# A change to a kernel

A Trainium2 kernel in Tile for eight cores. Each change is traced through the code before it is run; then its result is given, and at the end why.

## The inputs

From the reference program:

~~~python
kernel_name = 'mk_sandwich_d1_jaxref_r8_e312d3'
~~~

The reference program's inputs, by name, type and shape, before any split over the cores:

~~~text
L0_attn_x: bfloat16 [16, 256, 128]
L0_attn_W_qkv: bfloat16 [128, 384]
L0_attn_b_qkv: bfloat16 [384]
L0_attn_W_out: bfloat16 [128, 128]
L0_attn_b_out: bfloat16 [128]
L0_ffn_Wfc_s: bfloat16 [128, 512]
L0_ffn_bfc_s: bfloat16 [512]
L0_ffn_Wproj_s: bfloat16 [512, 128]
L0_ffn_bproj_s: bfloat16 [128]
L0_ffn_Wr: bfloat16 [128, 8]
L0_ffn_Wfc: bfloat16 [8, 128, 512]
L0_ffn_bfc: bfloat16 [8, 512]
L0_ffn_Wproj: bfloat16 [8, 512, 128]
L0_ffn_bproj: bfloat16 [8, 128]
~~~

## The kernel

This version passes the check below. Parts that the changes do not touch are left out, as marked.

~~~python
import math
import concourse.bass as bass
import concourse.tile as tile
from concourse import mybir
from concourse.kernels.custom_comms.operand import get_peer_info
from concourse.libnrt import PhysicalAddress, logical_to_physical_core_id
F32 = mybir.dt.float32
F16 = mybir.dt.float16
BF16 = mybir.dt.bfloat16
U32 = mybir.dt.uint32
ALU = mybir.AluOpType
ACT = mybir.ActivationFunctionType
P = 128
D = 128
NB = 2
NT = 4
H = 16
NE = 8
C = 4
HID = C * P
SCALE = 8 ** -0.5
CH = 64
EPS_HI = 134 * 2.0 ** -27
def input_shard_spec():
    return {"L0_attn_x": (("core_a", "core_b", "hbm"), None, None)}
def kernel(tc, ins, outs):
    nc = tc.nc
    out = outs[0]
    x = ins["L0_attn_x"]
    with (
        tc.sbuf_pool(name="const", bufs=1) as cp,
        tc.sbuf_pool(name="wts", bufs=1) as wp,
        tc.sbuf_pool(name="act", bufs=1) as ap,
        tc.sbuf_pool(name="work", bufs=3) as wk,
        tc.psum_pool(name="ph", bufs=2) as ph,
        tc.psum_pool(name="pa", bufs=2) as pa,
        tc.psum_pool(name="py", bufs=2) as py,
    ):
        nc.scalar.preload_act_table_set("natural_log_exp_and_others")
        x_sb = ap.tile([P, NB, 2, D], BF16, name="x_sb")
        xr = x[:, :, :].rearrange("b (p j) d -> b p j d", j=2)
        wqkv = wp.tile([P, 3 * D], BF16, name="wqkv")
        brow = wp.tile([P, 3 * D], BF16, name="brow")
        borow = wp.tile([P, D], BF16, name="borow")
        nc.sync.dma_start(out=x_sb[:, 0, :, :], in_=xr[0])
        nc.scalar.dma_start(out=wqkv[:], in_=ins["L0_attn_W_qkv"][:, :])
        nc.sync.dma_start(out=x_sb[:, 1, :, :], in_=xr[1])
        def zero(t, eng=None):
            (eng or nc.vector).memset(t.bitcast(F32), 0.0)
        onesr = cp.tile([P, P], F16, name="onesr")
# ... lines 51 to 53 left out
        epsd = cp.tile([P, H * 2], BF16, name="epsd")
# ... lines 55 to 57 left out
        ident = cp.tile([P, P], F16, name="ident")
        zero(ident[:])
        zero(brow[:])
        hblk = cp.tile([P, H], F32, name="hblk")
        nc.vector.memset(hblk[:], 1.0)
        mask01 = cp.tile([P, CH], F16, name="mask01")
        nc.vector.memset(mask01[:], 1.0)
        negm = cp.tile([P, 8, CH], BF16, name="negm")
        zero(negm[:])
        zero(borow[:])
        zrow = cp.tile([1, HID], BF16, name="zrow")
        zero(zrow[:])
        nc.scalar.dma_start(out=brow[0:1, :], in_=ins["L0_attn_b_qkv"][None, :])
        wout = wp.tile([P, D], BF16, name="wout")
        nc.sync.dma_start(out=wout[:], in_=ins["L0_attn_W_out"][:, :])
        nc.sync.dma_start(out=borow[0:1, :], in_=ins["L0_attn_b_out"][None, :])
        wrr = wp.tile([P, 2, NE], BF16, name="wrr")
        nc.sync.dma_start(out=wrr[:, 0, :], in_=ins["L0_ffn_Wr"][:, :])
        nc.sync.dma_start(out=wrr[:, 1, :], in_=ins["L0_ffn_Wr"][P - 1:P, :].broadcast_to([P, NE]))
        wraw = wp.tile([P, 9, HID], BF16, name="wraw")
        wlast = wp.tile([P, 9, HID], BF16, name="wlast")
        wfc = [wp.tile([P, HID], F16, name=f"wfc{e}") for e in range(9)]
        wpj = wp.tile([P, 9, C, D], BF16, name="wpj")
        bpj = wp.tile([P, D], BF16, name="bpj")
        zero(bpj[:])
        L = P - 1
# ... lines 84 to 100 left out
        epsc = cp.tile([P, 1], F32, name="epsc")
        nc.vector.memset(epsc[:], 1e-5)
        lnc = cp.tile([P, 1], F32, name="lnc")
# ... lines 104 to 116 left out
        hsel = cp.tile([P, 4], F32, name="hsel")
        identb = cp.tile([P, P], BF16, name="identb")
        vflat = [ap.tile([P, 2 * H * 2 * 9], F16, name=f"vblk{b}") for b in range(NB)]
# ... lines 120 to 124 left out
        iota8 = cp.tile([P, NE], F32, name="iota8")
        nc.gpsimd.iota(iota8[:], pattern=[[1, NE]], base=0, channel_multiplier=0,
                       allow_small_or_imprecise_dtypes=True)
        pm = cp.tile([P, 2, 2], F32, name="pm")
        nc.gpsimd.memset(pm[:, 0, :], 0.5)
        nc.gpsimd.memset(pm[:, 1, :], -0.5)
        neghalf = cp.tile([P, NT], F32, name="neghalf")
        nc.gpsimd.memset(neghalf[:], -0.5)
        gate = [ap.tile([P, 2, 9], F32, name=f"gate{b}") for b in range(NB)]
        gh = [ap.tile([P, 2, P], F16, name=f"gh{b}") for b in range(NB)]
# ... lines 135 to 137 left out
        def rsqrt_pool(dst, var):
            ve = wk.tile([P, 2], F32, name="ve")
            n = var.shape[1]
            nc.vector.tensor_scalar(out=ve[:, 0:n], in0=var, scalar1=1e-5, scalar2=None, op0=ALU.add)
            nc.gpsimd.tensor_tensor(out=dst, in0=ve[:, 0:n], in1=neghalf[:, 0:n], op=ALU.pow)
        def rsqrt_act(dst, var):
            n = var.shape[1]
            lnv = wk.tile([P, 2], F32, name="lnv")
            nc.scalar.activation(lnv[:, 0:n], var, ACT.Ln, bias=epsc[:])
            nc.scalar.activation(dst, lnv[:, 0:n], ACT.Exp, scale=-0.5)
        wqs = cp.tile([P, D], F16, name="wqs")
        bqs = cp.tile([P, D], F16, name="bqs")
        def scale_wq():
            nc.vector.tensor_scalar(out=wqs[:], in0=wqkv[:, 0:D], scalar1=SCALE, scalar2=None, op0=ALU.mult)
        def scale_bq():
            nc.vector.tensor_scalar(out=bqs[:], in0=brow[:, 0:D], scalar1=SCALE, scalar2=None, op0=ALU.mult)
        x1 = [[ap.tile([P, D], F32, name=f"x1_{b}{i}") for i in range(2)] for b in range(NB)]
        xf = [[ap.tile([P, D], F16, name=f"xf{b}{i}") for i in range(2)] for b in range(NB)]
        for b in range(NB):
            for i in range(2):
                nc.vector.memset(xf[b][i][:, D - 1:D], 1.0)
        xfT = [ap.tile([P, 2 * P], F16, name=f"xfT{b}") for b in range(NB)]
        acc = [[ap.tile([P, D], F32, name=f"acc{b}{i}") for i in range(2)] for b in range(NB)]
        out0 = ap.tile([P, 2, D], BF16, name="out0")
        out1 = ap.tile([P, 2, D], BF16, name="out1")
        wr = wp.tile([P, NE], F16, name="wr")
        S = [dict() for _ in range(NB)]
        def gather(cc, sem, dst, src):
            for arm in tc.SwitchCoreId([mybir.EngineType.Pool]):
                rank = arm.logical % 8
                first = arm.logical - rank
                at = [PhysicalAddress.from_phys(logical_to_physical_core_id(first + r, arm.node_id_4), node_id=arm.node_id_4)
                      for r in range(8)]
                if rank == 0:
                    cc.wait_entry_barrier(synchronizes=[dst[:]])
                    arrivals = sum(bin(get_peer_info(at[r], at[0]).peer_dma_mask).count("1") for r in range(1, 8))
                    cc.wait_inc(sem, arrivals, acquire=[dst[:]])
                else:
                    to = get_peer_info(at[rank], at[0])
                    cc.remote_dma(dst[:, rank, :], src, remote_sem=sem, pid=to.peer_pid, routing_id=to.peer_routing_id,
                                  dma_engine_mask=to.peer_dma_mask)
        hgs = {}
        ones2 = onesr[:].unsqueeze(1).broadcast_to([P, 2, P])
        def warm(n, pool, tag):
            w = pool.tile([P, 4, P], F32, name=tag)
            for _ in range(n):
                nc.tensor.matmul(w[:], lhsT=onesr[:], rhs=onesr[:].unsqueeze(1).broadcast_to([P, 4, P]), start=True, stop=True)
        def warm_s(b, n):
            for _ in range(n):
                nc.tensor.matmul(S[b]["ko"][:, 288:512], lhsT=onesr[:], rhs=ones2[:, :, 0:112], start=False, stop=True, skip_group_check=True)
        def warm_o(b, n):
            for _ in range(n):
                nc.tensor.matmul(S[b]["ko"][:, 0:256], lhsT=onesr[:], rhs=ones2, start=True, stop=True, skip_group_check=True)
        def ln1_bn(b, i):
            if i == 0:
                S[b]["mv"] = wk.tile([P, 2, 2], F32, name="mv")
                S[b]["rs"] = wk.tile([P, 2], F32, name="rs")
                S[b]["st1"] = [wk.tile([P, 6], F32, name="st", bufs=8) for _ in range(2)]
            nc.vector.bn_stats(out=S[b]["st1"][i][:], in_=x_sb[:, b, i, :])
        def ln1_fin(b):
            for i in range(2):
                nc.vector.bn_aggr(out=S[b]["mv"][:, i, :], in_=S[b]["st1"][i][:])
            rsqrt_act(S[b]["rs"][:], S[b]["mv"][:, :, 1])
        def ln1_apply(b):
            mv, rs = S[b]["mv"], S[b]["rs"]
            xn = wk.tile([P, 2, D], F16, name="xn", bufs=2)
            if b == 0:
                S[1]["tp2"] = S[0]["tp2"] = pa.tile([P, NB, 2, P], F16, name="a")
            tp = S[b]["tp2"][:, b, :, :]
            for i in range(2):
                nc.vector.tensor_scalar(out=xn[:, i, :], in0=x_sb[:, b, i, :], scalar1=mv[:, i, 0:1], scalar2=rs[:, i:i + 1],
                                        op0=ALU.subtract, op1=ALU.mult)
                nc.tensor.transpose(tp[:, i, :], xn[:, i, :], ident[:])
            S[b]["tp"] = tp
        def xnt(b, copy):
            xnT = wk.tile([P, 256], F16, name="xnT", bufs=2)
            copy(xnT[:].rearrange("k (p j) -> k j p", j=2), S[b]["tp"])
            S[b]["xnT"] = xnT
        def q_bias(b, q_ps, k_ps, one_bank):
            nc.tensor.matmul(k_ps, lhsT=brow[:, D:2 * D], rhs=ones2, start=True, stop=False, skip_group_check=True)
            nc.tensor.matmul(q_ps, lhsT=bqs[:], rhs=ones2, start=not one_bank, stop=False, skip_group_check=True)
            S[b]["qk"] = [q_ps, k_ps]
        def v_bias(b, v_ps):
            nc.tensor.matmul(v_ps[:], lhsT=onesr[:], rhs=brow[:, 2 * D:3 * D].unsqueeze(1).broadcast_to([P, 2, D]),
                             start=True, stop=False, skip_group_check=True)
            S[b]["v"] = v_ps
        def qk(b):
            xnT, qk_ps = S[b]["xnT"], S[b]["qk"]
            nc.tensor.matmul(qk_ps[0], lhsT=wqs[:], rhs=xnT[:], start=False, stop=True, skip_group_check=True)
            nc.tensor.matmul(qk_ps[1], lhsT=wqkv[:, D:2 * D], rhs=xnT[:], start=False, stop=True, skip_group_check=True)
        def expj(b, j):
            ee = wk.tile([P, 256], F16, name="eej", bufs=2)
            nc.scalar.activation(ee[:], S[b]["qk"][j], ACT.Exp)
            S[b].setdefault("ee", {})[j] = ee[:]
        def expf(b, both):
            ee = wk.tile([P, 2, 256], F16, name="ee", bufs=1)
            nc.scalar.activation(ee[:], both, ACT.Exp)
            S[b]["ee"] = [ee[:, j, :] for j in range(2)]
            S[b]["eef"] = ee[:]
        def vmm(b):
            xnT, v_ps = S[b]["xnT"], S[b]["v"]
            for i in range(2):
                nc.tensor.matmul(v_ps[:, i, :], lhsT=xnT[:, i * P:(i + 1) * P], rhs=wqkv[:, 2 * D:3 * D],
                                 start=False, stop=True, skip_group_check=True)
        def vev(b, c, copy):
            sl = slice(c * CH, (c + 1) * CH)
            copy(vblk[b][sl, :, :, c, 0:8], S[b]["v"][sl, :, :].rearrange("p i (h e) -> p i h e", h=H))
        def ee_min(ee):
            nc.vector.tensor_scalar(out=ee, in0=ee, scalar1=1.0, scalar2=1e-4, op0=ALU.min, op1=ALU.add)
        def feat(b, j):
            nm = "qk"[j] + "T"
            dst = ap.tile([P, 256], F16, name=f"{nm}{b}")
            S[b][nm] = dst
            nc.vector.scalar_tensor_tensor(out=dst[:], in0=S[b]["qk"][j], scalar=1.0001, in1=S[b]["ee"][j],
                                           op0=ALU.add, op1=ALU.max)
        def qx_new(b):
            S[b]["qx"] = ap.tile([P, 4, 256], F16, name=f"qx{b}")
        def qxa(b, j):
            nc.scalar.activation(S[b]["qx"][:, j, :], S[b]["qT"][:], ACT.Copy, scale=hsel[:, j:j + 1])
        def qxv(b, j, eng=None):
            (eng or nc.vector).tensor_scalar(out=S[b]["qx"][:, j, :], in0=S[b]["qT"][:], scalar1=hsel[:, j:j + 1], scalar2=None, op0=ALU.mult)
        def kt(b, pool, tag):
            ko = pool.tile([P, 512], F32, name=tag)
            S[b]["ko"] = ko
            S[b]["o"] = ko[:, 0:288].rearrange("p (h c e) -> p h c e", h=H, c=2)
            ktp = ko[:, 384:512].bitcast(F16).rearrange("p (i n) -> p i n", i=2)
            for i in range(2):
                nc.tensor.transpose(ktp[:, i, :], S[b]["kT"][:, i * P:(i + 1) * P], ident[:])
            S[b]["ktp"] = ktp
        def ktev(b):
            ktok = ap.tile([P, 2, P], F16, name=f"ktok{b}")
            nc.vector.tensor_copy(ktok[:], S[b]["ktp"])
            S[b]["ktok"] = ktok
        def sc_new(b):
            s0 = ph.tile([P, 2, 2, 4, CH], F32, name="h")
            s1 = ph.tile([P, 2, 2, 4, CH], F32, name="h")
            at = [s0[:, 0, :, :, :], s0[:, 1, :, :, :], s1[:, 0, :, :, :], s1[:, 1, :, :, :]]
            S[b]["s"] = {r: at[n] for n, r in enumerate(((0, 1, 2, 3), (1, 2, 3, 0))[b])}
            S[b]["PT"] = [wk.tile([P, 2, 4, CH], F16, name=f"PT{r}", bufs=2) for r in range(4)]
        def sc_mask(b, rs=(2, 3, 1)):
            for r in rs:
                nc.tensor.matmul(S[b]["s"][r], lhsT=identb[:], rhs=negm[:], start=True, stop=False, skip_group_check=True)
# ... lines 280 to 289 left out
        def relu_r(b, r):
            nc.scalar.activation(S[b]["PT"][r][:], S[b]["s"][r], ACT.Relu)
        def relu_i(b, r, i):
            nc.scalar.activation(S[b]["PT"][r][:, i, :, :], S[b]["s"][r][:, i, :, :], ACT.Relu)
        def maskv(b):
            nc.vector.tensor_tensor(out=S[b]["PT"][0][:], in0=S[b]["s"][0],
                                    in1=mask01[:].unsqueeze(1).unsqueeze(1).broadcast_to([P, 2, 4, CH]), op=ALU.mult)
        def states(b):
            ktok = S[b]["ktok"]
            st_ps = py.tile([P, 3, H, 9], F32, name="y")
            plan = [(0, 0, 0), (1, 0, 0), (2, 0, 0), (2, 1, 0), (1, 0, 1), (2, 0, 1)]
            for n, (g, i, c) in enumerate(plan):
                sl = slice(0, CH) if c == 0 else slice(0, P)
                nc.tensor.matmul(st_ps[:, g, :, :], lhsT=ktok[sl, i, :], rhs=vblk[b][sl, i, :, c, :],
                                 start=(n == 0), stop=(n == len(plan) - 1), skip_group_check=True)
            S[b]["st"] = st_ps
        def stm(b):
            t = wk.tile([P, 3, H, 9], F16, name="stm")
            nc.vector.tensor_tensor(out=t[:], in0=S[b]["st"][:],
                                    in1=hblk[:].unsqueeze(1).unsqueeze(3).broadcast_to([P, 3, H, 9]), op=ALU.mult)
            S[b]["stm"] = t
        def ao(b, groups):
            PT, o_ps = S[b]["PT"], S[b]["o"]
            for r in groups:
                for h in range(4):
                    for i in range(2):
                        nc.tensor.matmul(o_ps[i * CH:(i + 1) * CH, 4 * r + h, :, :], lhsT=PT[r][:, i, h, :],
                                         rhs=vblk[b][:, i, 4 * r + h, :, :], start=False, stop=False, skip_group_check=True)
        def ao_eps(b):
            nc.tensor.matmul(S[b]["o"][:, :, :, 8], lhsT=onesr[:], rhs=epsd[:].rearrange("p (h c) -> p h c", c=2), start=True,
                             stop=False, skip_group_check=True)
        def ao_states(b):
            qT, st, o_ps = S[b]["qT"], S[b]["stm"], S[b]["o"]
            for i in range(2):
                for c in range(2):
                    g = 2 * i + c
                    if g == 0:
                        continue
                    nc.tensor.matmul(o_ps[i * CH:(i + 1) * CH, :, c, :], lhsT=qT[:, g * CH:(g + 1) * CH], rhs=st[:, g - 1, :, :],
                                     start=False, stop=(c == 1), skip_group_check=True)
        def nrm1(b):
            S[b]["rec"] = wk.tile([P, H, 2], F32, name="rec")
            nc.vector.reciprocal(out=S[b]["rec"][:], in_=S[b]["o"][:, :, :, 8])
        def nrm2(b):
            o_sb = wk.tile([P, 2, H, 8], F16, name="o_sb")
            nc.vector.tensor_tensor(out=o_sb[:].rearrange("p c h e -> p h c e"), in0=S[b]["o"][:, :, :, 0:8],
                                    in1=S[b]["rec"][:].unsqueeze(3).broadcast_to([P, H, 2, 8]), op=ALU.mult)
            S[b]["osb"] = o_sb
        def tpo(b):
            o_sb = S[b]["osb"]
            tp = S[b]["ktp"]
            for c in range(2):
                nc.tensor.transpose(tp[:, c, :], o_sb[:, c, :, :].rearrange("p h e -> p (h e)"), ident[:])
            S[b]["tpo"] = tp
        def yp_bias(b):
            y_ps = pa.tile([P, 2, D], F32, name="a")
            nc.tensor.matmul(y_ps[:], lhsT=onesr[:], rhs=borow[:].unsqueeze(1).broadcast_to([P, 2, D]), start=True, stop=False,
                             skip_group_check=True)
            S[b]["yp"] = y_ps
        def ot(b, copy):
            oT = wk.tile([P, 2, 2, CH], F16, name="oT")
            copy(oT[:].rearrange("p i c q -> p c i q"), S[b]["tpo"].rearrange("p c (i q) -> p c i q", i=2))
            S[b]["oT"] = oT
        def wo(b):
            oT, y_ps = S[b]["oT"], S[b]["yp"]
            oTj = oT[:].rearrange("p i c q -> p (i c q)").rearrange("p (n j) -> p j n", j=2)
            for i in range(2):
                nc.tensor.matmul(y_ps[:, i, :], lhsT=oTj[:, i, :], rhs=wout[:], start=False, stop=True, skip_group_check=True)
        def pair(b, m, r):
            mv = wk.tile([P, 2, 2], F32, name="mvp", bufs=4)
            rs = wk.tile([P, 2], F32, name="rsp", bufs=4)
            S[b][m] = [mv[:, i, :] for i in range(2)]
            S[b][m + "t"] = mv
            S[b][r] = [rs[:, i:i + 1] for i in range(2)]
            S[b][r + "t"] = rs
            return mv, rs
        lnp = {}
        def ln_bn(b, m, i, src):
            if i == 0:
                lnp[b, m] = [wk.tile([P, 6], F32, name="st", bufs=8) for _ in range(2)]
            nc.vector.bn_stats(out=lnp[b, m][i][:], in_=src)
        def ln_fin(b, m, r, rsqrt):
            mv, rs = pair(b, m, r)
            for i in range(2):
                nc.vector.bn_aggr(out=mv[:, i, :], in_=lnp[b, m][i][:])
            rsqrt(rs[:], mv[:, :, 1])
        def ln_joint(b, src, m, r, rsqrt=rsqrt_pool):
            for i in range(2):
                ln_bn(b, m, i, src(i))
            ln_fin(b, m, r, rsqrt)
        def vx_eps(b):
            S[b]["vxe"] = ap.tile([P, 2], F32, name=f"vxe{b}")
            nc.vector.tensor_scalar(out=S[b]["vxe"][:], in0=S[b]["mv"][:, :, 1], scalar1=1e-5, scalar2=None, op0=ALU.add)
        def cov(b, i):
            if i == 0:
                S[b]["cov"] = wk.tile([P, 2], F32, name="cov")
            junk = wk.tile([P, D], F32, name="prod", bufs=2)
            nc.vector.scalar_tensor_tensor(out=junk[:], in0=x_sb[:, b, i, :], scalar=S[b]["mv"][:, i, 0:1],
                                           in1=S[b]["yp"][:, i, :], op0=ALU.subtract, op1=ALU.mult,
                                           accum_out=S[b]["cov"][:, i:i + 1])
        def rsqrt_act2(dst, var):
            lnv = wk.tile([P, 2], F32, name="lnv")
            nc.scalar.activation(lnv[:], var, ACT.Ln, bias=epsc[:])
            nc.scalar.activation(dst, lnv[:], ACT.Exp, scale=-0.5)
            S[0]["rs2"] = wk.tile([P, 2], F32, name="rs2", bufs=1)
            nc.scalar.activation(S[0]["rs2"][:], lnv[:], ACT.Exp, scale=-0.5, bias=lnc[:])
        def vy_half(b):
            S[b]["vy"] = wk.tile([P, 2], F32, name="vy")
            nc.vector.tensor_scalar(out=S[b]["vy"][:], in0=S[b]["mvbt"][:, :, 1], scalar1=D / 2.0, scalar2=None, op0=ALU.mult)
        def tt(eng, name, in0, in1, op):
            t = wk.tile([P, 2], F32, name=name)
            eng.tensor_tensor(out=t[:], in0=in0, in1=in1, op=op)
            return t[:]
        def x1_w2(b):
            S[b]["w"] = wk.tile([P, 2], F32, name="xw")
            for i in range(2):
                nc.vector.scalar_tensor_tensor(out=S[b]["w"][:, i:i + 1], in0=S[b]["vy"][:, i:i + 1], scalar=S[b]["rb"][i],
                                               in1=S[b]["cov"][:, i:i + 1], op0=ALU.mult, op1=ALU.add)
        def cov2(b):
            S[b]["c2"] = wk.tile([P, 2], F32, name="c2")
            nc.vector.tensor_scalar(out=S[b]["c2"][:], in0=S[b]["cov"][:], scalar1=2.0 / D, scalar2=None, op0=ALU.mult)
        def x1_rs_act(b):
            S[b]["rc"], lnv = [], [wk.tile([P, 1], F32, name="lnv1") for _ in range(2)]
            for i in range(2):
                nc.scalar.activation(lnv[i][:], S[b]["w"][:, i:i + 1], ACT.Ln, bias=S[b]["vxe"][:, i:i + 1],
                                     scale=S[b]["rs2"][:, i:i + 1])
            for i in range(2):
                rc = wk.tile([P, 1], F32, name="rc1", bufs=4)
                nc.scalar.activation(rc[:], lnv[i][:], ACT.Exp, scale=-0.5)
                S[b]["rc"].append(rc[:])
        def x1_rs_pool(b):
            g, rs = nc.gpsimd, S[b]["rbt"][:]
            w = tt(g, "pw", tt(g, "pt", S[b]["mvbt"][:, :, 1], rs, ALU.mult), S[b]["c2"][:], ALU.add)
            ve = tt(g, "pv", tt(g, "pu", w, rs, ALU.mult), S[b]["vxe"][:], ALU.add)
            rc = wk.tile([P, 2], F32, name="rc2", bufs=1)
            g.tensor_tensor(out=rc[:], in0=ve, in1=neghalf[:, 0:2], op=ALU.pow)
            S[b]["rc"] = [rc[:, i:i + 1] for i in range(2)]
        def x1_cm(b):
            S[b]["cm"] = wk.tile([P, 2], F32, name="cm", bufs=2)
            nc.vector.tensor_tensor(out=S[b]["cm"][:], in0=S[b]["mvbt"][:, :, 0], in1=S[b]["rbt"][:], op=ALU.mult)
        def x1_mc(b):
            mc = tt(nc.vector, "mc", S[b]["cm"][:], S[b]["mv"][:, :, 0], ALU.add)
            S[b]["mc"] = [mc[:, i:i + 1] for i in range(2)]
        def x1_add(b, i):
            nc.vector.scalar_tensor_tensor(out=x1[b][i][:], in0=S[b]["yp"][:, i, :], scalar=S[b]["rb"][i],
                                           in1=x_sb[:, b, i, :], op0=ALU.mult, op1=ALU.add)
        def xf_apply(b, i):
            nc.vector.tensor_scalar(out=xf[b][i][:, 0:D - 1], in0=x1[b][i][:, 0:D - 1], scalar1=S[b]["mc"][i],
                                    scalar2=S[b]["rc"][i], op0=ALU.subtract, op1=ALU.mult)
        def xf_tr(b, i):
            if i == 0:
                S[b]["tpx"] = pa.tile([P, 2 * P], F16, name="a")
            nc.tensor.transpose(S[b]["tpx"][:, i * P:(i + 1) * P], xf[b][i][:], ident[:])
        def xf_ev(b, copy):
            copy(xfT[b][:], S[b]["tpx"][:])
        def xf_ev1(b, i, copy):
            copy(xfT[b][:, i * P:(i + 1) * P], S[b]["tpx"][i])
        def x1_fix(b):
            for i in range(2):
                nc.gpsimd.tensor_scalar(out=x1[b][i][:], in0=x1[b][i][:], scalar1=S[b]["cm"][:, i:i + 1], scalar2=0.0,
                                        op0=ALU.subtract, op1=ALU.add)
        def logits(b):
            lg = pa.tile([P, 2, NE], F32, name="a")
            for i in range(2):
                nc.tensor.matmul(lg[:, i, :], lhsT=xfT[b][:, i * P:(i + 1) * P], rhs=wr[:], start=True, stop=True)
            S[b]["lg"] = lg
        def route_max(b):
            S[b]["mx"] = wk.tile([P, 2, NE], F32, name="mx")
            for i in range(2):
                nc.vector.max(out=S[b]["mx"][:, i, :], in_=S[b]["lg"][:, i, :])
        def route_ix(b):
            S[b]["ix"] = wk.tile([P, 2, NE], U32, name="ix")
            for i in range(2):
                nc.vector.max_index(out=S[b]["ix"][:, i, :], in_max=S[b]["mx"][:, i, :], in_values=S[b]["lg"][:, i, :])
        def route_dd(b):
            S[b]["dd"] = wk.tile([P, 2], F32, name="dd")
            mx = S[b]["mx"]
            nc.vector.tensor_tensor(out=S[b]["dd"][:], in0=mx[:, :, 0], in1=mx[:, :, 1], op=ALU.subtract)
        def route_ixf(b):
            S[b]["ixf"] = wk.tile([P, 2, 2], F32, name="ixf")
            nc.vector.tensor_copy(S[b]["ixf"][:], S[b]["ix"][:, :, 0:2])
        def route1(b):
            route_max(b)
            route_ix(b)
            route_dd(b)
            route_ixf(b)
        def tanh(b):
            th = wk.tile([P, 2], F32, name="th")
            nc.scalar.activation(th[:], S[b]["dd"][:], ACT.Tanh, scale=0.5)
            S[b]["th"] = th
        def route2(b):
            ixf, th = S[b]["ixf"], S[b]["th"]
            oh = wk.tile([P, 2, 2, NE], F32, name="oh")
            nc.vector.tensor_tensor(out=oh[:], in0=iota8[:].unsqueeze(1).unsqueeze(1).broadcast_to([P, 2, 2, NE]),
                                    in1=ixf[:].rearrange("p i k -> p k i").unsqueeze(3).broadcast_to([P, 2, 2, NE]),
                                    op=ALU.is_equal)
            ab = wk.tile([P, 2, 2], F32, name="ab")
            nc.gpsimd.tensor_tensor(out=ab[:], in0=S[b]["th"][:].unsqueeze(1).broadcast_to([P, 2, 2]), in1=pm[:], op=ALU.mult)
            nc.gpsimd.tensor_scalar(out=ab[:], in0=ab[:], scalar1=0.5, scalar2=None, op0=ALU.add)
            nc.gpsimd.tensor_tensor(out=oh[:], in0=oh[:], in1=ab[:].unsqueeze(3).broadcast_to([P, 2, 2, NE]), op=ALU.mult)
            nc.gpsimd.tensor_tensor(out=gate[b][:, :, 1:9], in0=oh[:, 0, :, :], in1=oh[:, 1, :, :], op=ALU.add)
        gTs = {}
        def gate_h(b):
            nc.gpsimd.tensor_copy(gh[b][:, :, 0:9], gate[b][:])
        def gate_tr(b):
            S[b]["gtp"] = pa.tile([P, 2, P], F16, name="a")
            for i in range(2):
                nc.tensor.transpose(S[b]["gtp"][:, i, :], gh[b][:, i, :], ident[:])
        def gate_ev(b, copy):
            gTs[b] = wk.tile([P, 2, P], F16, name="gT", bufs=2)
            copy(gTs[b][:], S[b]["gtp"][:])
        def fc(u, parts=1):
            e, b = u
            h_ps = ph.tile([P, C, 256], F32, name="h")
            n = 256 // parts
            for t in range(0, 256, n):
                for c in range(C):
                    wsl = wfc[e][:].rearrange("p (q c) -> p c q", c=C)[:, c, :]
                    nc.tensor.matmul(h_ps[:, c, t:t + n], lhsT=wsl, rhs=xfT[b][:, t:t + n], start=True, stop=True)
            hgs[u] = h_ps
        def act(u):
            hg = wk.tile([P, C, 256], F16, name="hg", bufs=6)
            nc.scalar.activation(hg[:], hgs[u][:], ACT.Gelu_apprx_tanh)
            hgs[u] = hg
        yps = {}
        def proj(u, tiles=(0, 1), pool=None):
            e, b = u
            hg = hgs[u]
            y_ps = pa.tile([P, 2, D], F32, name="a") if pool is pa else py.tile([P, 2, D], F32, name="y")
            for n, i in enumerate(tiles):
                if e == 0:
                    nc.tensor.matmul(y_ps[:, n, :], lhsT=gTs[b][:, i, :], rhs=bpj[:], start=(n == 0), stop=False,
                                     skip_group_check=True)
                for c in range(C):
                    nc.tensor.matmul(y_ps[:, n, :], lhsT=hg[:, c, i * P:(i + 1) * P], rhs=wpj[:, e, c, :],
                                     start=(e != 0 and c == 0 and n == 0), stop=(c == C - 1), skip_group_check=True)
                yps[u, i] = y_ps[:, n, :]
        def accum(u, i):
            e, b = u
            y, g, a = yps[u, i], gate[b][:, i, e:e + 1], acc[b][i][:]
            if e == 0:
                nc.vector.tensor_tensor(out=a, in0=y, in1=a, op=ALU.add)
            elif e == 1:
                nc.vector.tensor_scalar(out=a, in0=y, scalar1=g, scalar2=None, op0=ALU.mult)
            else:
                nc.vector.scalar_tensor_tensor(out=a, in0=y, scalar=g, in1=a, op0=ALU.mult, op1=ALU.add)
        def f_center(b, i):
            nc.vector.tensor_scalar(out=acc[b][i][:], in0=acc[b][i][:], scalar1=S[b]["mvd"][i][:, 0:1], scalar2=None,
                                    op0=ALU.subtract)
        def f_out(b, i, dst):
            nc.vector.scalar_tensor_tensor(out=dst, in0=acc[b][i][:], scalar=S[b]["rd"][i], in1=x1[b][i][:], op0=ALU.mult,
                                           op1=ALU.add)
        fst = {}
        def f_bn(b, i):
            fst[i] = wk.tile([P, 6], F32, name="st", bufs=8)
            nc.vector.bn_stats(out=fst[i][:], in_=acc[b][i][:])
        def f_fin(b):
            mv = [wk.tile([P, 2], F32, name="mvc", bufs=4) for _ in range(2)]
            rd = [wk.tile([P, 1], F32, name="rc", bufs=4) for _ in range(2)]
            lnv = [wk.tile([P, 1], F32, name="lnv1") for _ in range(2)]
            S[b]["mvd"], S[b]["rd"] = [m[:] for m in mv], [r[:] for r in rd]
            for i in range(2):
                nc.vector.bn_aggr(out=mv[i][:], in_=fst[i][:])
            for i in range(2):
                nc.scalar.activation(lnv[i][:], mv[i][:, 1:2], ACT.Ln, bias=epsc[:])
            for i in range(2):
                nc.scalar.activation(rd[i][:], lnv[i][:], ACT.Exp, scale=-0.5)
        def back_tables():
            nc.scalar.preload_act_table_set("natural_log_exp_and_others")
        def switch_tables(rc):
            junk = wk.tile([P, 1], F32, name="junk")
            nc.scalar.activation(junk[:], rc, ACT.Gelu_apprx_tanh)
        every0 = ap.tile([P, 8, 2 * D], BF16, name="every0")
        every1 = ap.tile([P, 8, 2 * D], BF16, name="every1")
        outr = out[:, :, :].rearrange("(r b) (p j) d -> b p r (j d)", b=NB, j=2)
        nc.gpsimd.memset(every1[:].rearrange("p r f -> p (r f)").bitcast(F32), 0.0)
        units = [(e, b) for b in range(NB) for e in (1, 2, 3, 4, 5, 6, 7, 8, 0)]
        def wprep(e):
            nc.gpsimd.tensor_tensor(out=wfc[e][:], in0=wraw[:, e, :], in1=wlast[:, e, :], op=ALU.subtract)
        ET = mybir.EngineType
        with tc.manual_schedule(engines={ET.PE, ET.DVE, ET.Activation, ET.Pool}):
            V, A = nc.vector.tensor_copy, nc.scalar.copy
# ... lines 572 to 577 left out
            scale_bq()
            nc.vector.tensor_copy(identb[:], ident[:])
            sc_new(0)
            q_bias(0, *[S[0]["s"][r][:, 0, :, :].rearrange("p j q -> p (j q)") for r in (2, 0)], False)
            ln1_apply(0)
            v0 = py.tile([P, 2, D], F32, name="y")
            v1 = pa.tile([P, 2, D], F32, name="a")
# ... lines 585 to 598 left out
            qk1 = py.tile([P, 2, 256], F32, name="y")
# ... lines 600 to 670 left out
            relu_i(1, 3, 1)
            switch_tables(S[0]["rc"][1])
            states(1)
            ao_eps(1)
# ... lines 675 to 679 left out
            S[0]["tpx"] = [pa.tile([P, P], F16, name="a") for _ in range(2)]
            tpx = S[0]["tpx"]
            nc.tensor.transpose(tpx[0][:], xf[0][0][:], ident[:])
            xf_apply(0, 1)
            nc.tensor.transpose(tpx[1][:], xf[0][1][:], ident[:])
            xf_ev1(0, 0, V)
            xf_ev1(0, 1, V)
            for e in (6, 7):
                wprep(e)
            maskv(1)
            stm(1)
            fc(units[0], 2)
            act(units[0])
            logits(0)
            ao(1, (3,))
            yp_bias(1)
            fc(units[1])
            ao(1, (0,))
            ao_states(1)
            route_max(0)
            route_ix(0)
            route_dd(0)
            route_ixf(0)
            tanh(0)
            act(units[1])
            route2(0)
            nrm1(1)
            nrm2(1)
            wprep(8)
            wprep(0)
            U = units
            mid = {
                1: lambda: wo(1),
                5: lambda: gate_tr(0),
                6: lambda: (xf_ev(1, A), gate_ev(0, A)),
                7: lambda: logits(1),
                8: lambda: tanh(1),
                12: lambda: (gate_tr(1), gate_ev(1, A)),
            }
            def accs(n, between=()):
                accum(U[n], 0)
                for f in between:
                    f()
                accum(U[n], 1)
            yp1 = lambda i: S[1]["yp"][:, i, :]
            dve = {
                0: lambda: (tpo(1), gate_h(0), ot(1, V), accs(0)),
                1: lambda: (ln_bn(1, "mvb", 0, yp1(0)), ln_bn(1, "mvb", 1, yp1(1)),
                            ln_fin(1, "mvb", "rb", rsqrt_pool), accs(1), cov(1, 0), cov(1, 1), cov2(1), x1_rs_pool(1)),
                2: lambda: (accs(2), x1_cm(1), x1_add(1, 0), x1_mc(1), x1_add(1, 1)),
                3: lambda: (accs(3), xf_apply(1, 0), xf_apply(1, 1), x1_fix(0), x1_fix(1)),
                7: lambda: (route1(1), accs(7)),
                8: lambda: (route2(1), accs(8)),
            }
            PIECES = 9
            todo = [(n, i) for n in range(PIECES, 18) for i in range(2)]
            between = {
                9: lambda: gate_h(1),
                10: lambda: (ln_bn(0, "mvd", 0, acc[0][0][:]), ln_bn(0, "mvd", 1, acc[0][1][:]), ln_fin(0, "mvd", "rd", rsqrt_pool)),
                11: lambda: (f_center(0, 0), f_center(0, 1)),
                12: lambda: (f_out(0, 0, out0[:, 0, :]), f_out(0, 1, out0[:, 1, :])),
            }
            def pieces(n, k):
                now, todo[:] = todo[:k], todo[k:]
                for m, i in now:
                    proj(U[m], (i,), pa if i else None)
                for j, (m, i) in enumerate(now):
                    accum(U[m], i)
                    if j == 0 and n in between:
                        between[n]()
            def slot(n):
                if n == 6:
                    xf_tr(1, 0)
                    xf_tr(1, 1)
                if n + 2 < 18:
                    fc(U[n + 2])
                if n in mid:
                    mid[n]()
                if n + 2 < 18:
                    act(U[n + 2])
                if n == 15:
                    back_tables()
                if n < PIECES:
                    proj(U[n])
                    dve[n]() if n in dve else accs(n)
                else:
                    pieces(n, 1 if n in (11, 13) else 2)
            for n in range(13):
                slot(n)
            with tc.collective(replica_groups=[list(range(8))], shared_outs=[every0[:], every1[:]], sems=2) as cc:
                cc.remote_dma_broadcast_einops(every0[:], out0[:].rearrange("p t d -> p (t d)"), remote_sem=cc.sems[0],
                                               repeat="R p f -> S p R f")
                cc.wait_inc(cc.sems[0], 16, acquire=[every0[:]])
                nc.sync.dma_start(out=outr[0], in_=every0[:])
                for n in range(13, 16):
                    slot(n)
                while todo:
                    pieces(16, 2)
                f_bn(1, 0)
                f_bn(1, 1)
                f_fin(1)
                f_center(1, 0)
                f_center(1, 1)
                f_out(1, 0, out1[:, 0, :])
                f_out(1, 1, out1[:, 1, :])
                gather(cc, cc.sems[1], every1, out1[:].rearrange("p t d -> p (t d)"))
                nc.sync.dma_start(out=outr[1][:, 1:8, :], in_=every1[:, 1:8, :])
                nc.scalar.dma_start(out=outr[1][:, 0, :], in_=out1[:].rearrange("p t d -> p (t d)"))
~~~

## The check

Each version is built for the chip and then run in the instruction-level simulator with its race detector on. The run must end, and the outputs must be finite and agree with the reference within bounds. A version can fail by a data race, a semaphore race, a deadlock, NaN or inf, wrong values, a read of memory that it has not written, or a refusal by the build. The simulator fills memory that was never written with NaN and refuses most reads of bytes that still belong to an earlier tile. Tile gives a tile its slot at its first write; tiles of one tag take their slots in the order in which the code first writes them, while other ready work may be reordered; a deadlock over slots is found when the kernel is built.

## Change 1, to the kernel above

~~~diff
--- before.py
+++ after.py
@@ -2,6 +2,7 @@
 import concourse.bass as bass
 import concourse.tile as tile
 from concourse import mybir
+from concourse.ap import dram_disjoint_views
 from concourse.kernels.custom_comms.operand import get_peer_info
 from concourse.libnrt import PhysicalAddress, logical_to_physical_core_id
 F32 = mybir.dt.float32
@@ -44,7 +45,7 @@
         borow = wp.tile([P, D], BF16, name="borow")
         nc.sync.dma_start(out=x_sb[:, 0, :, :], in_=xr[0])
         nc.scalar.dma_start(out=wqkv[:], in_=ins["L0_attn_W_qkv"][:, :])
-        nc.sync.dma_start(out=x_sb[:, 1, :, :], in_=xr[1])
+        nc.sync.dma_start(out=x_sb[:, 1, :, :], in_=x[1].rearrange("(i p) d -> p i d", i=2))
         def zero(t, eng=None):
             (eng or nc.vector).memset(t.bitcast(F32), 0.0)
         onesr = cp.tile([P, P], F16, name="onesr")
@@ -158,23 +159,25 @@
                 nc.vector.memset(xf[b][i][:, D - 1:D], 1.0)
         xfT = [ap.tile([P, 2 * P], F16, name=f"xfT{b}") for b in range(NB)]
         acc = [[ap.tile([P, D], F32, name=f"acc{b}{i}") for i in range(2)] for b in range(NB)]
+        accB = ap.tile([P, D], F32, name="accB")
+        accBh = ap.tile([P, D], F16, name="accBh")
         out0 = ap.tile([P, 2, D], BF16, name="out0")
-        out1 = ap.tile([P, 2, D], BF16, name="out1")
+        out1 = [ap.tile([P, D], BF16, name=f"out1{i}") for i in range(2)]
         wr = wp.tile([P, NE], F16, name="wr")
         S = [dict() for _ in range(NB)]
-        def gather(cc, sem, dst, src):
+        def gather(cc, sem, buf, dst, src):
             for arm in tc.SwitchCoreId([mybir.EngineType.Pool]):
                 rank = arm.logical % 8
                 first = arm.logical - rank
                 at = [PhysicalAddress.from_phys(logical_to_physical_core_id(first + r, arm.node_id_4), node_id=arm.node_id_4)
                       for r in range(8)]
                 if rank == 0:
-                    cc.wait_entry_barrier(synchronizes=[dst[:]])
+                    cc.wait_entry_barrier(synchronizes=[buf])
                     arrivals = sum(bin(get_peer_info(at[r], at[0]).peer_dma_mask).count("1") for r in range(1, 8))
-                    cc.wait_inc(sem, arrivals, acquire=[dst[:]])
+                    cc.wait_inc(sem, arrivals, acquire=[buf])
                 else:
                     to = get_peer_info(at[rank], at[0])
-                    cc.remote_dma(dst[:, rank, :], src, remote_sem=sem, pid=to.peer_pid, routing_id=to.peer_routing_id,
+                    cc.remote_dma(dst(rank), src, remote_sem=sem, pid=to.peer_pid, routing_id=to.peer_routing_id,
                                   dma_engine_mask=to.peer_dma_mask)
         hgs = {}
         ones2 = onesr[:].unsqueeze(1).broadcast_to([P, 2, P])
@@ -211,7 +214,7 @@
             S[b]["tp"] = tp
         def xnt(b, copy):
             xnT = wk.tile([P, 256], F16, name="xnT", bufs=2)
-            copy(xnT[:].rearrange("k (p j) -> k j p", j=2), S[b]["tp"])
+            copy(xnT[:].rearrange("k (p j) -> k j p", j=2) if b == 0 else xnT[:].rearrange("k (j p) -> k j p", j=2), S[b]["tp"])
             S[b]["xnT"] = xnT
         def q_bias(b, q_ps, k_ps, one_bank):
             nc.tensor.matmul(k_ps, lhsT=brow[:, D:2 * D], rhs=ones2, start=True, stop=False, skip_group_check=True)
@@ -352,7 +355,7 @@
             S[b]["oT"] = oT
         def wo(b):
             oT, y_ps = S[b]["oT"], S[b]["yp"]
-            oTj = oT[:].rearrange("p i c q -> p (i c q)").rearrange("p (n j) -> p j n", j=2)
+            oTj = oT[:].rearrange("p i c q -> p (i c q)").rearrange("p (n j) -> p j n" if b == 0 else "p (j n) -> p j n", j=2)
             for i in range(2):
                 nc.tensor.matmul(y_ps[:, i, :], lhsT=oTj[:, i, :], rhs=wout[:], start=False, stop=True, skip_group_check=True)
         def pair(b, m, r):
@@ -498,41 +501,56 @@
         def gate_ev(b, copy):
             gTs[b] = wk.tile([P, 2, P], F16, name="gT", bufs=2)
             copy(gTs[b][:], S[b]["gtp"][:])
-        def fc(u, parts=1):
-            e, b = u
+        def fc(n, parts=1):
+            b, ((e0, i0), (e1, i1)) = units[n]
             h_ps = ph.tile([P, C, 256], F32, name="h")
-            n = 256 // parts
-            for t in range(0, 256, n):
+            if e0 == e1:
+                w = 256 // parts
+                todo = [(e0, t, t, w) for t in range(0, 256, w)]
+            else:
+                todo = [(e0, 0, i0 * P, P), (e1, P, i1 * P, P)]
+            for e, at, t, w in todo:
                 for c in range(C):
                     wsl = wfc[e][:].rearrange("p (q c) -> p c q", c=C)[:, c, :]
-                    nc.tensor.matmul(h_ps[:, c, t:t + n], lhsT=wsl, rhs=xfT[b][:, t:t + n], start=True, stop=True)
-            hgs[u] = h_ps
-        def act(u):
-            hg = wk.tile([P, C, 256], F16, name="hg", bufs=6)
-            nc.scalar.activation(hg[:], hgs[u][:], ACT.Gelu_apprx_tanh)
-            hgs[u] = hg
+                    nc.tensor.matmul(h_ps[:, c, at:at + w], lhsT=wsl, rhs=xfT[b][:, t:t + w], start=True, stop=True)
+            hgs[n] = h_ps
+        def act(n):
+            hg = wk.tile([P, C, 256], F16, name="hg", bufs=7)
+            nc.scalar.activation(hg[:], hgs[n][:], ACT.Gelu_apprx_tanh)
+            hgs[n] = hg
         yps = {}
-        def proj(u, tiles=(0, 1), pool=None):
-            e, b = u
-            hg = hgs[u]
+        def proj(n, halves=(0, 1), pool=None):
+            b, parts = units[n]
+            hg = hgs[n]
             y_ps = pa.tile([P, 2, D], F32, name="a") if pool is pa else py.tile([P, 2, D], F32, name="y")
-            for n, i in enumerate(tiles):
+            for k, s in enumerate(halves):
+                e, i = parts[s]
+                y = y_ps[:, k, :]
                 if e == 0:
-                    nc.tensor.matmul(y_ps[:, n, :], lhsT=gTs[b][:, i, :], rhs=bpj[:], start=(n == 0), stop=False,
-                                     skip_group_check=True)
+                    nc.tensor.matmul(y, lhsT=gTs[b][:, i, :], rhs=bpj[:], start=(k == 0), stop=False, skip_group_check=True)
+                last = e == 0 and b == 1 and i == 1
                 for c in range(C):
-                    nc.tensor.matmul(y_ps[:, n, :], lhsT=hg[:, c, i * P:(i + 1) * P], rhs=wpj[:, e, c, :],
-                                     start=(e != 0 and c == 0 and n == 0), stop=(c == C - 1), skip_group_check=True)
-                yps[u, i] = y_ps[:, n, :]
-        def accum(u, i):
-            e, b = u
-            y, g, a = yps[u, i], gate[b][:, i, e:e + 1], acc[b][i][:]
+                    nc.tensor.matmul(y, lhsT=hg[:, c, s * P:(s + 1) * P], rhs=wpj[:, e, c, :],
+                                     start=(e != 0 and c == 0 and k == 0), stop=(c == C - 1 and not last), skip_group_check=True)
+                if last:
+                    nc.tensor.matmul(y, lhsT=ident[:], rhs=accBh[:], start=False, stop=True, skip_group_check=True)
+                yps[n, s] = y
+        def accum(n, s):
+            b, parts = units[n]
+            e, i = parts[s]
+            y, g, a = yps[n, s], gate[b][:, i, e:e + 1], acc[b][i][:]
+            dst, first = a, e == 1
+            if b == 1 and i == 1 and e:
+                first = e <= 2
+                if e % 2:
+                    a = accB[:]
+                    dst = accBh[:] if e == 7 else a
             if e == 0:
-                nc.vector.tensor_tensor(out=a, in0=y, in1=a, op=ALU.add)
-            elif e == 1:
-                nc.vector.tensor_scalar(out=a, in0=y, scalar1=g, scalar2=None, op0=ALU.mult)
+                nc.vector.tensor_tensor(out=dst, in0=y, in1=a, op=ALU.add)
+            elif first:
+                nc.vector.tensor_scalar(out=dst, in0=y, scalar1=g, scalar2=None, op0=ALU.mult)
             else:
-                nc.vector.scalar_tensor_tensor(out=a, in0=y, scalar=g, in1=a, op0=ALU.mult, op1=ALU.add)
+                nc.vector.scalar_tensor_tensor(out=dst, in0=y, scalar=g, in1=a, op0=ALU.mult, op1=ALU.add)
         def f_center(b, i):
             nc.vector.tensor_scalar(out=acc[b][i][:], in0=acc[b][i][:], scalar1=S[b]["mvd"][i][:, 0:1], scalar2=None,
                                     op0=ALU.subtract)
@@ -540,30 +558,33 @@
             nc.vector.scalar_tensor_tensor(out=dst, in0=acc[b][i][:], scalar=S[b]["rd"][i], in1=x1[b][i][:], op0=ALU.mult,
                                            op1=ALU.add)
         fst = {}
-        def f_bn(b, i):
-            fst[i] = wk.tile([P, 6], F32, name="st", bufs=8)
-            nc.vector.bn_stats(out=fst[i][:], in_=acc[b][i][:])
-        def f_fin(b):
-            mv = [wk.tile([P, 2], F32, name="mvc", bufs=4) for _ in range(2)]
-            rd = [wk.tile([P, 1], F32, name="rc", bufs=4) for _ in range(2)]
-            lnv = [wk.tile([P, 1], F32, name="lnv1") for _ in range(2)]
-            S[b]["mvd"], S[b]["rd"] = [m[:] for m in mv], [r[:] for r in rd]
-            for i in range(2):
-                nc.vector.bn_aggr(out=mv[i][:], in_=fst[i][:])
-            for i in range(2):
-                nc.scalar.activation(lnv[i][:], mv[i][:, 1:2], ACT.Ln, bias=epsc[:])
-            for i in range(2):
-                nc.scalar.activation(rd[i][:], lnv[i][:], ACT.Exp, scale=-0.5)
+        def f_stats(b, i):
+            st = wk.tile([P, 6], F32, name="st", bufs=8)
+            mv = wk.tile([P, 2], F32, name="mvc", bufs=4)
+            nc.vector.bn_stats(out=st[:], in_=acc[b][i][:])
+            nc.vector.bn_aggr(out=mv[:], in_=st[:])
+            S[b].setdefault("mvd", {})[i] = mv[:]
+        def f_rs(b, i, rsqrt):
+            rd = wk.tile([P, 1], F32, name="rc", bufs=4)
+            rsqrt(rd[:], S[b]["mvd"][i][:, 1:2])
+            S[b].setdefault("rd", {})[i] = rd[:]
         def back_tables():
             nc.scalar.preload_act_table_set("natural_log_exp_and_others")
         def switch_tables(rc):
             junk = wk.tile([P, 1], F32, name="junk")
             nc.scalar.activation(junk[:], rc, ACT.Gelu_apprx_tanh)
         every0 = ap.tile([P, 8, 2 * D], BF16, name="every0")
-        every1 = ap.tile([P, 8, 2 * D], BF16, name="every1")
-        outr = out[:, :, :].rearrange("(r b) (p j) d -> b p r (j d)", b=NB, j=2)
+        every1 = ap.tile([P, 8, D], BF16, name="every1")
+        every2 = nc.dram_tensor("every2", [8, P, D], BF16)
         nc.gpsimd.memset(every1[:].rearrange("p r f -> p (r f)").bitcast(F32), 0.0)
-        units = [(e, b) for b in range(NB) for e in (1, 2, 3, 4, 5, 6, 7, 8, 0)]
+        nc.sync.dma_start(out=every2.ap().rearrange("r (a s) d -> (r a) (s d)", s=8), in_=every1[:].rearrange("p r f -> p (r f)"))
+        views = dram_disjoint_views(out[:, :, :], 3)
+        outb0 = views[0].rearrange("(r b) (p j) d -> b p r (j d)", b=NB, j=2)[0]
+        outb1 = [views[1 + i].rearrange("(r b) (i p) d -> b i p r d", b=NB, i=2)[1][i] for i in range(2)]
+        outb1w = views[2].rearrange("(r b) (i q s) d -> b i q r (s d)", b=NB, i=2, q=16)[1][1]
+        units = [(0, ((e, 0), (e, 1))) for e in (1, 2, 3, 4, 5, 6, 7, 8, 0)]
+        units += [(1, ((e, 0), (e + 1, 0))) for e in (1, 3, 5, 7)] + [(1, ((0, 0), (0, 1)))]
+        units += [(1, ((e, 1), (e + 1, 1))) for e in (1, 3, 5, 7)]
         def wprep(e):
             nc.gpsimd.tensor_tensor(out=wfc[e][:], in0=wraw[:, e, :], in1=wlast[:, e, :], op=ALU.subtract)
         ET = mybir.EngineType
@@ -688,12 +709,12 @@
                 wprep(e)
             maskv(1)
             stm(1)
-            fc(units[0], 2)
-            act(units[0])
+            fc(0, 2)
+            act(0)
             logits(0)
             ao(1, (3,))
             yp_bias(1)
-            fc(units[1])
+            fc(1)
             ao(1, (0,))
             ao_states(1)
             route_max(0)
@@ -701,26 +722,25 @@
             route_dd(0)
             route_ixf(0)
             tanh(0)
-            act(units[1])
+            act(1)
             route2(0)
             nrm1(1)
             nrm2(1)
             wprep(8)
             wprep(0)
-            U = units
             mid = {
                 1: lambda: wo(1),
                 5: lambda: gate_tr(0),
                 6: lambda: (xf_ev(1, A), gate_ev(0, A)),
                 7: lambda: logits(1),
                 8: lambda: tanh(1),
-                12: lambda: (gate_tr(1), gate_ev(1, A)),
+                11: lambda: (gate_tr(1), gate_ev(1, A)),
             }
             def accs(n, between=()):
-                accum(U[n], 0)
+                accum(n, 0)
                 for f in between:
                     f()
-                accum(U[n], 1)
+                accum(n, 1)
             yp1 = lambda i: S[1]["yp"][:, i, :]
             dve = {
                 0: lambda: (tpo(1), gate_h(0), ot(1, V), accs(0)),
@@ -732,19 +752,23 @@
                 8: lambda: (route2(1), accs(8)),
             }
             PIECES = 9
-            todo = [(n, i) for n in range(PIECES, 18) for i in range(2)]
+            todo = [(n, s) for n in range(PIECES, 18) for s in range(2) if (n, s) != (13, 1)] + [(13, 1)]
             between = {
-                9: lambda: gate_h(1),
-                10: lambda: (ln_bn(0, "mvd", 0, acc[0][0][:]), ln_bn(0, "mvd", 1, acc[0][1][:]), ln_fin(0, "mvd", "rd", rsqrt_pool)),
-                11: lambda: (f_center(0, 0), f_center(0, 1)),
-                12: lambda: (f_out(0, 0, out0[:, 0, :]), f_out(0, 1, out0[:, 1, :])),
+                9: lambda: (gate_h(1), ln_bn(0, "mvd", 0, acc[0][0][:]), ln_bn(0, "mvd", 1, acc[0][1][:]),
+                            ln_fin(0, "mvd", "rd", rsqrt_pool)),
+                10: lambda: (f_center(0, 0), f_center(0, 1)),
+                11: lambda: (f_out(0, 0, out0[:, 0, :]), f_out(0, 1, out0[:, 1, :])),
+                14: lambda: (f_stats(1, 0), f_rs(1, 0, rsqrt_pool)),
+                15: lambda: (f_center(1, 0), f_out(1, 0, out1[0][:])),
             }
+            banks = [py, pa]
             def pieces(n, k):
                 now, todo[:] = todo[:k], todo[k:]
-                for m, i in now:
-                    proj(U[m], (i,), pa if i else None)
-                for j, (m, i) in enumerate(now):
-                    accum(U[m], i)
+                for m, s in now:
+                    proj(m, (s,), banks[0])
+                    banks.reverse()
+                for j, (m, s) in enumerate(now):
+                    accum(m, s)
                     if j == 0 and n in between:
                         between[n]()
             def slot(n):
@@ -752,36 +776,36 @@
                     xf_tr(1, 0)
                     xf_tr(1, 1)
                 if n + 2 < 18:
-                    fc(U[n + 2])
+                    fc(n + 2)
                 if n in mid:
                     mid[n]()
                 if n + 2 < 18:
-                    act(U[n + 2])
+                    act(n + 2)
                 if n == 15:
                     back_tables()
                 if n < PIECES:
-                    proj(U[n])
+                    proj(n)
                     dve[n]() if n in dve else accs(n)
                 else:
-                    pieces(n, 1 if n in (11, 13) else 2)
-            for n in range(13):
+                    pieces(n, 1 if n in (11, 14) else 2)
+            for n in range(12):
                 slot(n)
-            with tc.collective(replica_groups=[list(range(8))], shared_outs=[every0[:], every1[:]], sems=2) as cc:
+            with tc.collective(replica_groups=[list(range(8))], shared_outs=[every0[:], every1[:], every2.ap()], sems=3) as cc:
                 cc.remote_dma_broadcast_einops(every0[:], out0[:].rearrange("p t d -> p (t d)"), remote_sem=cc.sems[0],
                                                repeat="R p f -> S p R f")
                 cc.wait_inc(cc.sems[0], 16, acquire=[every0[:]])
-                nc.sync.dma_start(out=outr[0], in_=every0[:])
-                for n in range(13, 16):
+                nc.sync.dma_start(out=outb0, in_=every0[:])
+                for n in range(12, 16):
                     slot(n)
+                gather(cc, cc.sems[1], every1[:], lambda r: every1[:, r, :], out1[0][:])
+                nc.sync.dma_start(out=outb1[0][:, 1:8, :], in_=every1[:, 1:8, :])
+                nc.scalar.dma_start(out=outb1[0][:, 0, :], in_=out1[0][:])
                 while todo:
                     pieces(16, 2)
-                f_bn(1, 0)
-                f_bn(1, 1)
-                f_fin(1)
-                f_center(1, 0)
+                f_stats(1, 1)
+                f_rs(1, 1, rsqrt_act)
                 f_center(1, 1)
-                f_out(1, 0, out1[:, 0, :])
-                f_out(1, 1, out1[:, 1, :])
-                gather(cc, cc.sems[1], every1, out1[:].rearrange("p t d -> p (t d)"))
-                nc.sync.dma_start(out=outr[1][:, 1:8, :], in_=every1[:, 1:8, :])
-                nc.scalar.dma_start(out=outr[1][:, 0, :], in_=out1[:].rearrange("p t d -> p (t d)"))
+                f_out(1, 1, out1[1][:])
+                gather(cc, cc.sems[2], every2.ap(), lambda r: every2.ap()[r], out1[1][:])
+                nc.sync.dma_start(out=outb1w[:, 1:8, :], in_=every2.ap().rearrange("r (q s) d -> q r (s d)", q=16)[:, 1:8, :])
+                nc.scalar.dma_start(out=outb1[1][:, 0, :], in_=out1[1][:])
~~~

### Trace

1. The diff, in order.
 - A new import, `dram_disjoint_views`.
 - The batch 1 load of `x_sb` uses rows `(i p)`.
 - New `accB` (F32) and `accBh` (F16). `out1` becomes two [P, D] tiles.
 - `gather` takes `buf` and a function `dst(rank)`.
 - `xnt` and `wo` get a second pattern for b=1.
 - `fc`, `act`, `proj` and `accum` are indexed by unit number. Tag `hg` gets 7 slots.
 - `f_stats` and `f_rs` replace `f_bn` and `f_fin`.
 - `every1` shrinks to [P, 8, D], and DRAM `every2` [8, P, D] is new.
 - The output becomes three views, and the b=1 units pair experts by tile.
 - `mid` 12 moves to 11, `between` shifts, and `pieces` alternates pools.
 - The collective opens after slot 11 with three semaphores, and there are two gathers.

2. Token layout of batch 1. The load puts token 128i+p at row p, tile i. Does the attention still see token order? `tp[:, i, :]` holds column p of tile i, and the copy goes to `xnT[:].rearrange("k (j p) -> k j p", j=2)`, so column 128j+p is token 128j+p. Then `oT` flattens (i c q) to token 128i+64c+q, and `"p (j n) -> p j n"` gives tile j rows 128j to 128j+127. Both `cov` and `x1_add` pair `x_sb[:, b, i, :]` with `yp[:, i, :]`, which now agree. The output rows `(i p)` agree too. The layout is consistent at each printed place.

3. `fc`. Unit 9 is (1, ((1,0),(2,0))), so the list is (1, 0, 0, 128) and (2, 128, 0, 128): columns 0..127 get expert 1 of tile 0, and 128..255 get expert 2 of tile 0. Unit 14 reads `xfT[1][:, 128:256]` for both parts. Unit 13 has equal experts and takes one pass of 256. Each matmul has start and stop set. Two c values share a 2 KiB bank, so a later start clears bits of a finished neighbour. The Trainium skill's PSUM page says that start clears bits and not data, so nothing is lost. The local `todo` in `fc` shadows nothing in `pieces`.

4. Order of pieces. `todo` is (9,0),(9,1),...,(12,1),(13,0),(14,0),...,(17,1),(13,1), 18 entries. Slots 9 and 10 take two each, 11 takes (11,0), 12 takes (11,1),(12,0), 13 takes (12,1),(13,0), 14 takes (14,0), 15 takes (14,1),(15,0). The loop then takes (15,1),(16,0); (16,1),(17,0); (17,1),(13,1). That is 4+1+2+2+1+2+6 = 18. Nothing is dropped.

5. Slots of `hg`. `act(17)` in slot 15 is the 18th tile and takes the slot of unit 10, last read by `proj(10,(1,))` in slot 10. Unit 13 lives to the last piece, and no later tile needs its slot. Does any earlier one stall? `act(16)` in slot 14 needs unit 9, finished in slot 9. No cycle here.

6. `accum` for b=1, i=1. e=1 writes `accB` by `tensor_scalar`, e=2 writes `acc[1][1]` likewise (`first = e <= 2`). e=3 and 5 add into `accB`; e=7 reads `accB` and writes `accBh`; e=4, 6, 8 add into `acc[1][1]`. e=0 keeps `dst = a = acc[1][1]` because of `and e`. So every buffer is written before its first read, and each expert counts once. For i=0, e=1 initialises `acc[1][0]` in piece (9,0), before e=2 in (9,1).

7. The extra matmul. In (13,1) the chain is the `bpj` start, four `c` with no stop, then `lhsT=ident[:], rhs=accBh[:]` with stop. Both operands are F16 in SBUF, and the output is fp32 PSUM. `accBh` is written in `accum(17,0)`, in the preceding `pieces` call, so PE waits on a DVE instruction ahead of everything that needs this product. Could DVE be waiting on it? Only `accum(13,1)` reads that output, and it comes later in DVE order. Closed.

8. PSUM slots. `banks` starts as [py, pa]; (9,0) takes py, (9,1) pa, and so on. `gate_tr(1)` in slot 11 is the third "a" tile after (9,1) and (10,1), and (9,1) was read in slot 9. `gate_h(1)` runs in slot 9, ahead of it. `gate_ev(1, A)` fills `gTs[1]` in slot 11, and the first reader is (13,0) in slot 13. Within a pair, the two projections use different pools, and both accumulations follow. PE never needs a slot that only a later DVE line would release.

9. Statistics. Batch 0 ends with unit 8 in slot 8, so `ln_bn(0, ...)` in slot 9 reads finished sums; `f_center` is in 10, `f_out` in 11, and the broadcast after slot 11 has its source. Tile 0 of batch 1 ends with (13,0) in slot 13; `f_stats(1, 0)` is in 14 and `f_out(1, 0, ...)` in 15. `rsqrt_pool` has n=1: `ve[:, 0:1]` and `neghalf[:, 0:1]`, matching shapes. `rsqrt_act` for tile 1 follows `back_tables()`, with the Ln and Exp set in place.

10. Does Pool hang? Its order is broadcast, `wait_inc(cc.sems[0], 16)`, the pow of slot 14, gather 1, gather 2. The pow waits on the other cores' broadcasts, and those need `out0`. Rank 0's wait in gather 1 needs the others' `out1[0]`, which needs their pow, before their own gather. After gather 1 nothing on Pool is needed for `out1[1]`, since `f_rs(1, 1, rsqrt_act)` is on ScalarE. No cycle.

11. Semaphores. There are three, one per transfer, and `sems=3`. Gather 1 uses `sems[1]` and gather 2 uses `sems[2]`, so the two arrivals cannot fill one another's count, the mixing that the Trainium skill's DMA page warns of. `wait_entry_barrier` is now called twice in rank 0; the printed code does not show its inside.

12. `every2`. The initial DMA writes [(r a), (s d)] = [128, 1024] from `every1` as [128, 1024], after the memset. Could a remote write into rank 0 cross that? `every2.ap()` is in `shared_outs` and in `synchronizes=[buf]`, like `every1`. The remote destination `every2.ap()[r]` is [128, 128], as is `out1[1][:]`. The Trainium skill's hang page counts a remote DMA into HBM as an ordinary form of remote write. The final read is [16, 7, 1024] on both sides: 256 = 2·16·8, with rows of 128 contiguous. Columns r=1..7 and r=0 do not overlap. Slots 1..7 on ranks other than 0 hold zeros, so no read is of unwritten bytes.

13. Space grows by 512 + 256 + 2048 − 2048 bytes per partition, so no sum is needed.

14. Weighing. Indexing, layouts, slots and Pool order all close. The riskiest new access is the remote write to DRAM `every2` with its second entry barrier; it is closed by `shared_outs=[every0[:], every1[:], every2.ap()], sems=3` and `acquire=[buf]`. What remains is how the builder treats a DRAM destination, which no printed line contradicts. The forecast is a pass.

Verdict before the run: it passes the check (chance of passing: 77 in 100).

### Result

The version passed the check.

## Why change 1 passed

A near version produced NaN or inf:

~~~text
concourse.bass_interp.WorkerFailure: Worker process crashed during simulation: 2 (exit code 1), 3 (exit code 1), 4 (exit code 1), 5 (exit code 1), 6 (exit code 1), 7 (exit code 1), 8 (exit code 1)
Worker 2 raised bass_rust.NonfiniteError: every2 has 114688 nan elements, 100%
(The other workers' errors are in this exception's `raised`, and on stderr.)
~~~

From that version to this one:

~~~diff
--- before.py
+++ after.py
@@ -578,4 +578,5 @@
         every2 = nc.dram_tensor("every2", [8, P, D], BF16)
         nc.gpsimd.memset(every1[:].rearrange("p r f -> p (r f)").bitcast(F32), 0.0)
+        nc.sync.dma_start(out=every2.ap().rearrange("r (a s) d -> (r a) (s d)", s=8), in_=every1[:].rearrange("p r f -> p (r f)"))
         views = dram_disjoint_views(out[:, :, :], 3)
         outb0 = views[0].rearrange("(r b) (p j) d -> b p r (j d)", b=NB, j=2)[0]
~~~

It could most easily have broken at the last DRAM read. In `gather`, only `rank == 0` receives; each other rank runs only `cc.remote_dma`, so nothing arrives in its own `every2`. Yet the read stands outside the arms and runs on all eight cores: `in_=every2.ap().rearrange("r (q s) d -> q r (s d)", q=16)[:, 1:8, :]`.

Those bytes come from one place, the DMA `out=every2.ap().rearrange("r (a s) d -> (r a) (s d)", s=8)`. It copies the zeroed `every1` over all 8·128·128 elements, after the memset and before the collective opens.

The near version lacks that line alone. Its message, "every2 has 114688 nan elements, 100%", counts 7·128·128, exactly the 16·7·1024 elements of that read. Workers 2 to 8 crashed; worker 1 is absent, likely rank 0, whose slots 1 to 7 are filled by the seven senders. The wait it declares with `acquire=[buf]` covers its read.

The deciding rule is the checker's: never-written memory holds NaN. In the earlier kernel `every1` was the only such buffer, and its `memset` protected the same read on ranks 1 to 7. For `every2` on rank 0, `every2.ap()` in `shared_outs` keeps the zero fill ahead of the arrivals; the pass bears that out in the simulator only.

On a chip. No chip run of this version is shown, and a pass in the simulator leaves that open.

The trace in hindsight. The forecast was right. Step 12 decided it: it traced the initial DMA and ended "Slots 1..7 on ranks other than 0 hold zeros", which the near run confirms.

Step 10 is false where it puts `wait_inc(cc.sems[0], 16)` in the Pool order and says "The pow waits on the other cores' broadcasts": `cc.wait_inc` executes nothing by default and holds 0 engines; later accesses of the buffers in `acquire=` wait. No cycle still follows.

The result settles the doubts about the second entry barrier and the DRAM destination for build and simulator. Step 12 is also false where it says that the hang page counts a remote DMA into HBM "as an ordinary form of remote write": in its condition for hangs beside crossbar transposes, that page counts such a DMA only as the semaphore write that ends it. The outcome does not turn on this. The counts of steps 4, 5, 12 and 13 recount correctly.

To carry over. When a gather that only one rank receives is given a new buffer, especially in DRAM, check who writes every slot that the other ranks still read after the switch; `acquire` and `shared_outs` order accesses but fill nothing.
